# A change to a kernel

A Trainium2 kernel in Tile for eight cores. Each change is traced through the code before it is run; then its result is given, and at the end why.

## The reference

~~~python
import numpy as np
import jax
import jax.numpy as jnp
def _softmax(x, axis=-1):
    return jax.nn.softmax(x, axis=axis)
def _gelu(x):
    return jax.nn.gelu(x, approximate=True)
def _silu(x):
    return jax.nn.silu(x)
def _sigmoid(x):
    return jax.nn.sigmoid(x)
def _layernorm(x, axis=-1, eps=1e-05):
    m = jnp.mean(x, axis=axis, keepdims=True)
    v = jnp.var(x, axis=axis, keepdims=True)
    return (x - m) / jnp.sqrt(v + eps)
def _scatter_add(tgt, idx, src, axis=0):
    return tgt.at[idx].add(src)
def _segment_sum(src, seg, n):
    return jax.ops.segment_sum(src, seg, n)
kernel_name = 'mk_prb_d1_jaxref_r8_b42707'
def setup_float32(seed: int=0):
    np.random.seed(seed)
    _w = jnp.asarray
    def _L0_attn_setup():
        import jax, jax.numpy as jnp
        import numpy as np
        B, T, D, R = (4, 256, 128, 32)
        key = jax.random.key(0)
        kx, ku = jax.random.split(key)
        x = jax.random.normal(kx, (B, T, D), dtype=jnp.float32)
        U = jax.random.normal(ku, (D, R), dtype=jnp.float32) * 0.05
        return {'x': x, 'U': U}
    _L0_attn_in = _L0_attn_setup()
    def _L0_ffn_setup():
        import jax, jax.numpy as jnp
        import numpy as np
        B, S, H = (4, 256, 128)
        E, K = (8, 2)
        I_R, I_S = (4 * H, 8 * H)
        CAP_FACTOR = 1.25
        SCALE = 1.0
        key = jax.random.key(0)
        ks = jax.random.split(key, 9)
        std = 0.02
        return {'x': jax.random.normal(ks[0], (B, S, H), jnp.float32), 'router_w': std * jax.random.normal(ks[1], (E, H), jnp.float32), 'rg': std * jax.random.normal(ks[2], (E, H, I_R), jnp.float32), 'ru': std * jax.random.normal(ks[3], (E, H, I_R), jnp.float32), 'rd': std * jax.random.normal(ks[4], (E, I_R, H), jnp.float32), 'sg': std * jax.random.normal(ks[5], (H, I_S), jnp.float32), 'su': std * jax.random.normal(ks[6], (H, I_S), jnp.float32), 'sd': std * jax.random.normal(ks[7], (I_S, H), jnp.float32)}
    _L0_ffn_in = _L0_ffn_setup()
    _d = {'L0_attn_x': _L0_attn_in['x'], 'L0_attn_U': _L0_attn_in['U'], 'L0_ffn_router_w': _L0_ffn_in['router_w'], 'L0_ffn_rg': _L0_ffn_in['rg'], 'L0_ffn_ru': _L0_ffn_in['ru'], 'L0_ffn_rd': _L0_ffn_in['rd'], 'L0_ffn_sg': _L0_ffn_in['sg'], 'L0_ffn_su': _L0_ffn_in['su'], 'L0_ffn_sd': _L0_ffn_in['sd']}
    _x0 = _d['L0_attn_x']
    _d['L0_attn_x'] = jax.random.normal(jax.random.fold_in(jax.random.key(0), 1), (4, 512, 128), dtype=_x0.dtype)
    del _x0
    return _d
def reference_float32(L0_attn_x, L0_attn_U, L0_ffn_router_w, L0_ffn_rg, L0_ffn_ru, L0_ffn_rd, L0_ffn_sg, L0_ffn_su, L0_ffn_sd):
    def _L0_attn_ref(x, U):
        import jax, jax.numpy as jnp
        import numpy as np
        B, T, D, R = (4, 256, 128, 32)
        y = jnp.einsum('btd,dr->btr', x, U)
        n = jnp.sum(y * y, axis=-1)
        cross = jnp.einsum('btr,bjr->btj', y, y)
        dist_sq = n[:, :, None] + n[:, None, :] - 2.0 * cross
        attn = jax.nn.softmax(-dist_sq, axis=-1)
        return jnp.einsum('btj,bjd->btd', attn, x)
    def _L0_ffn_ref(x, router_w, rg, ru, rd, sg, su, sd):
        import jax, jax.numpy as jnp
        import numpy as np
        B, S, H = (4, 256, 128)
        E, K = (8, 2)
        I_R, I_S = (4 * H, 8 * H)
        CAP_FACTOR = 1.25
        SCALE = 1.0
        b, s, h = x.shape
        T = b * s
        capacity = max(int(CAP_FACTOR * T / E), 1)
        xf = x.reshape(T, h)
        eps = jnp.finfo(x.dtype).eps
        xn = xf * jax.lax.rsqrt(jnp.mean(xf * xf, axis=-1, keepdims=True) + eps)
        logits = xn @ router_w.T
        probs = jax.nn.softmax(logits, axis=-1)
        topk_p, topk_i = jax.lax.top_k(probs, K)
        rw = topk_p / jnp.sum(topk_p, axis=-1, keepdims=True)
        one_hot = jax.nn.one_hot(topk_i, E, dtype=x.dtype)
        mask = one_hot.sum(1)
        wdense = (one_hot * rw[..., None]).sum(1)
        sel = mask.T.astype(bool)
        order = jnp.argsort(~sel, axis=1, stable=True)
        dispatch = order[:, :capacity]
        count = sel.sum(axis=1)
        valid = (jnp.arange(capacity)[None, :] < count[:, None]).astype(x.dtype)
        xg = xf[dispatch]
        gate = jax.nn.silu(jnp.einsum('ech,ehi->eci', xg, rg))
        up = jnp.einsum('ech,ehi->eci', xg, ru)
        eout = jnp.einsum('eci,eih->ech', gate * up, rd)
        w = jnp.take_along_axis(wdense.T, dispatch, axis=1)
        contrib = eout * (w * valid)[..., None]
        routed = jnp.zeros_like(xf).at[dispatch.reshape(-1)].add(contrib.reshape(-1, h))
        shared = jax.nn.silu(x @ sg) * (x @ su) @ sd
        return shared + SCALE * routed.reshape(b, s, h)
    x = L0_attn_x
    xn = _layernorm(x, axis=-1)
    x = x + _L0_attn_ref(xn, L0_attn_U) + _L0_ffn_ref(xn, L0_ffn_router_w, L0_ffn_rg, L0_ffn_ru, L0_ffn_rd, L0_ffn_sg, L0_ffn_su, L0_ffn_sd)
    return x
_drawn_inputs = setup_float32
def setup_float32(seed=0):
    import zlib
    import numpy as np
    out = dict(_drawn_inputs(seed))
    spreads = {}
    factors = {'L0_attn_U': 8.0,
     'L0_ffn_router_w': 8.0,
     'L0_ffn_rg': 8.0,
     'L0_ffn_ru': 8.0,
     'L0_ffn_rd': 8.0,
     'L0_ffn_sg': 6.802,
     'L0_ffn_su': 6.762,
     'L0_ffn_sd': 6.765}
    for name, (base, spread) in spreads.items():
        noise = np.random.default_rng([zlib.crc32(name.encode()), seed]).standard_normal(out[name].shape)
        drawn = base * np.exp(spread * noise) if base else spread * noise
        out[name] = jnp.asarray(drawn.astype(out[name].dtype))
    for name, factor in factors.items():
        out[name] = (out[name] * factor).astype(out[name].dtype)
    return out
def setup_inputs():
    return {k: jnp.asarray(v).astype(jnp.bfloat16) for k, v in setup_float32(0).items()}
def reference(**inputs):
    out = reference_float32(**{k: v.astype(jnp.float32) for k, v in inputs.items()})
    return jax.tree.map(lambda v: v.astype(jnp.bfloat16), out)
~~~

## The kernel

This version passes the check below. Lines that stand in the diff are not repeated here, as marked.

~~~python
import concourse.bass as bass
from concourse import mybir
A = mybir.AluOpType
F = mybir.ActivationFunctionType
AX = mybir.AxisListType
# ... lines 6 to 17 stand in the diff
        "L0_ffn_rg": (("core_a", "core_b", "hbm"), None, None),
        "L0_ffn_ru": (("core_a", "core_b", "hbm"), None, None),
        "L0_ffn_rd": (("core_a", "core_b", "hbm"), None, None),
# ... lines 21 to 310 stand in the diff
~~~

## The check

Each version is built for the chip and then run in the instruction-level simulator with its race detector on. The run must end, and the outputs must be finite and agree with the reference within bounds. A version can fail by a data race, a semaphore race, a deadlock, NaN or inf, wrong values, a read of memory that it has not written, or a refusal by the build. The simulator fills memory that was never written with NaN and refuses most reads of bytes that still belong to an earlier tile. Tile gives a tile its slot at its first write; tiles of one tag take their slots in the order in which the code first writes them, while other ready work may be reordered; a deadlock over slots is found when the kernel is built.

## Change 1, to the kernel above

~~~diff
--- before.py
+++ after.py
@@ -6,12 +6,14 @@
 BF = mybir.dt.bfloat16
 FH = mybir.dt.float16
 FP = mybir.dt.float32
+ENG = mybir.EngineType
 CAP = 320
 CHUNKS = [(0, 128), (128, 128), (256, 64)]
 BIG = 512.0
 OFFMAX = 400.0
 LN_EPS = 1e-5
 RMS_EPS = 1.1920928955078125e-07
+NA = 44
 def input_shard_spec():
     return {
         "L0_attn_x": (("core_a", "core_b"), "hbm", None),
@@ -21,290 +23,337 @@
     }
 def kernel(tc, ins, outs):
     nc = tc.nc
-    x_d = ins["L0_attn_x"][:, :, :].rearrange("a (p i) h -> (a p) i h", i=2)
-    out_d = outs[0][:, :, :].flatten_outer_dims().rearrange("(r p i) h -> p r (i h)", r=8, i=2)
     with (
         tc.sbuf_pool(name="sb", bufs=1) as sb,
         tc.psum_pool(name="ps", bufs=1) as ps,
+        tc.manual_schedule(engines={ENG.PE, ENG.Activation, ENG.DVE, ENG.Pool, ENG.SP}),
     ):
-        def S(shape, dtype, name):
-            return sb.tile(shape, dtype, name=name)
-        def P(shape, dtype, name, tag, bufs):
-            return ps.tile(shape, dtype, name=name, tag=tag, bufs=bufs)
-        pid_v = nc.vector.partition_id()
-        pid_g = nc.gpsimd.partition_id()
-        pid_t = nc.tensor.partition_id()
-        x = S([128, 2, 128], BF, "x")
-        nc.sync.dma_start(out=x[:], in_=x_d)
-        rw = S([8, 128], BF, "rw")
-        nc.scalar.dma_start(out=rw[:], in_=ins["L0_ffn_router_w"][:, :])
-        u = S([128, 32], BF, "u")
-        sg = S([128, 1024], BF, "sg")
-        nc.sync.dma_start(out=sg[:], in_=ins["L0_ffn_sg"][:, :])
-        su = S([128, 1024], BF, "su")
-        nc.sync.dma_start(out=su[:], in_=ins["L0_ffn_su"][:, :])
-        rg = S([128, 512], BF, "rg")
-        nc.sync.dma_start(out=rg[:], in_=ins["L0_ffn_rg"][:, :, :].rearrange("e h i -> h (e i)"))
-        ru = S([128, 512], BF, "ru")
-        nc.sync.dma_start(out=ru[:], in_=ins["L0_ffn_ru"][:, :, :].rearrange("e h i -> h (e i)"))
-        sd = S([128, 8, 128], BF, "sd")
-        nc.sync.dma_start(out=sd[:], in_=ins["L0_ffn_sd"][:, :].rearrange("(p k) h -> p k h", k=8))
-        rd = S([128, 4, 128], BF, "rd")
-        nc.sync.dma_start(out=rd[:], in_=ins["L0_ffn_rd"][:, :, :].rearrange("e (p k) h -> p (e k) h", k=4))
-        nc.scalar.dma_start(out=u[:], in_=ins["L0_attn_U"][:, :])
-        ident = S([128, 128], BF, "ident")
-        ones_b = S([128, 128], BF, "ones_b")
-        nc.vector.memset(ones_b[:], 1.0)
-        nc.gpsimd.affine_select(out=ident[:], in_=ones_b[:], pattern=[[-1, 128]], compare_op=A.is_equal,
-                                fill=0.0, base=0, channel_multiplier=1)
-        tri_i = S([128, 128], BF, "tri_i")
-        nc.gpsimd.affine_select(out=tri_i[:], in_=ones_b[:], pattern=[[1, 128]], compare_op=A.is_ge,
-                                fill=0.0, base=0, channel_multiplier=-1)
-        tri_s = S([128, 128], BF, "tri_s")
-        nc.gpsimd.affine_select(out=tri_s[:], in_=ones_b[:], pattern=[[1, 128]], compare_op=A.is_gt,
-                                fill=0.0, base=0, channel_multiplier=-1)
-        nhalf = S([128, 4], FP, "nhalf")
-        nc.gpsimd.memset(nhalf[:], -0.5)
-        iota_c = S([128, CAP], FH, "iota_c")
-        nc.gpsimd.iota(iota_c[:], [[1, CAP]], base=int(BIG) + 1, channel_multiplier=0,
-                       allow_small_or_imprecise_dtypes=True)
-        cidx = S([128, 3], FP, "cidx")
-        nc.gpsimd.iota(cidx[:], [[128, 3]], base=int(BIG) + 1, channel_multiplier=1,
-                       allow_small_or_imprecise_dtypes=True)
-        identh = S([128, 128], FH, "identh")
-        nc.gpsimd.tensor_copy(identh[:], ident[:])
-        rmask = S([128, 16], FP, "rmask")
-        nc.vector.memset(rmask[:, 0:8], 1.0)
-        nc.vector.memset(rmask[:, 8:16], 0.0)
-        zero8 = S([128, 8], FP, "zero8")
-        nc.vector.memset(zero8[:], 0.0)
-        offs = S([128, 9], FP, "offs")
-        nc.vector.memset(offs[:, 0:1], 0.0)
-        kc = S([96, 256], BF, "kc")
-        nc.vector.memset(kc[:], -0.5)
-        nc.vector.memset(kc[0:32], 0.0)
-        ka = S([96, 512], BF, "ka")
-        nc.vector.memset(ka[:], -0.5)
-        kx = S([128, 4, 129], BF, "kx")
-        nc.vector.memset(kx[:, :, 128:129], 1.0)
-        u3 = S([128, 96], BF, "u3")
-        msg = S([128, 24], FP, "msg")
-        msg_all = S([128, 8, 24], FP, "msg_all")
-        xn = S([128, 2, 128], BF, "xn")
-        xn_all = S([128, 8, 256], BF, "xn_all")
-        eo = [S([n, 128], BF, f"eo{k}") for k, (_, n) in enumerate(CHUNKS)]
-        eo_all = [S([n, 8, 128], BF, f"eo_all{k}") for k, (_, n) in enumerate(CHUNKS)]
-        fin = S([128, 256], BF, "fin")
-        fin_all = S([128, 8, 256], BF, "fin_all")
-        shared = [msg_all[:], xn_all[:]] + [t[:] for t in eo_all] + [fin_all[:]]
-        with tc.collective(replica_groups=[list(range(8))], shared_outs=shared, sems=6) as cc:
-            s_msg, s_xn, s_e0, s_e1, s_e2, s_fin = cc.sems
-            s_e = [s_e0, s_e1, s_e2]
-            prw = P([128, 8], BF, "prw", "sm", 2)
-            nc.tensor.transpose(prw[:], rw[:], ident[0:8, 0:8])
-            rwt = S([128, 9], BF, "rwt")
-            nc.vector.tensor_copy(rwt[:, 0:8], prw[:])
-            nc.gpsimd.tensor_copy(rwt[:, 8:9], rwt[:, bass.ds(pid_g, 1)])
-            pws = P([128, 8], FP, "pws", "sm", 2)
-            nc.tensor.matmul(pws[:], lhsT=ones_b[:], rhs=rwt[:, 0:8], start=True, stop=True)
-            wsum = S([128, 8], FP, "wsum")
-            nc.scalar.copy(wsum[:], pws[:])
-            pxt = P([128, 2, 128], BF, "pxt", "sm", 2)
+        body(tc, nc, sb, ps, ins, outs)
+def body(tc, nc, sb, ps, ins, outs):
+    V, G, T, SC = nc.vector, nc.gpsimd, nc.tensor, nc.scalar
+    x_d = ins["L0_attn_x"][:, :, :].rearrange("a (p i) h -> (a p) i h", i=2)
+    out_d = outs[0][:, :, :].flatten_outer_dims().rearrange("(r p i) h -> p r (i h)", r=8, i=2)
+    def S(shape, dtype, name):
+        return sb.tile(shape, dtype, name=name)
+    def P(shape, dtype, name, tag, bufs):
+        return ps.tile(shape, dtype, name=name, tag=tag, bufs=bufs)
+    x = S([128, 2, 128], BF, "x")
+    nc.sync.dma_start(out=x[:], in_=x_d)
+    rw = S([8, 128], BF, "rw")
+    SC.dma_start(out=rw[:], in_=ins["L0_ffn_router_w"][:, :])
+    sg = S([128, 1024], BF, "sg")
+    nc.sync.dma_start(out=sg[:], in_=ins["L0_ffn_sg"][:, :])
+    su = S([128, 1024], BF, "su")
+    nc.sync.dma_start(out=su[:], in_=ins["L0_ffn_su"][:, :])
+    u = S([128, 32], BF, "u")
+    nc.sync.dma_start(out=u[:], in_=ins["L0_attn_U"][:, :])
+    rg = S([128, 512], BF, "rg")
+    nc.sync.dma_start(out=rg[:], in_=ins["L0_ffn_rg"][:, :, :].rearrange("e h i -> h (e i)"))
+    ru = S([128, 512], BF, "ru")
+    nc.sync.dma_start(out=ru[:], in_=ins["L0_ffn_ru"][:, :, :].rearrange("e h i -> h (e i)"))
+    rd = S([128, 4, 128], BF, "rd")
+    nc.sync.dma_start(out=rd[:], in_=ins["L0_ffn_rd"][:, :, :].rearrange("e (p k) h -> p (e k) h", k=4))
+    sd = S([128, 8, 128], BF, "sd")
+    nc.sync.dma_start(out=sd[:], in_=ins["L0_ffn_sd"][:, :].rearrange("(p k) h -> p k h", k=8))
+    SC.preload_act_table(F.Silu)
+    ones_b = S([128, 128], BF, "ones_b")
+    V.memset(ones_b[:], 1.0)
+    wz = S([128, 512], BF, "wz")
+    V.memset(wz[:], 0.0)
+    pid_v = V.partition_id()
+    ident = S([128, 128], BF, "ident")
+    G.affine_select(out=ident[:], in_=ones_b[:], pattern=[[-1, 128]], compare_op=A.is_equal,
+                    fill=0.0, base=0, channel_multiplier=1)
+    tri_i = S([128, 128], BF, "tri_i")
+    G.affine_select(out=tri_i[:], in_=ones_b[:], pattern=[[1, 128]], compare_op=A.is_ge,
+                    fill=0.0, base=0, channel_multiplier=-1)
+    tri_s = S([128, 128], BF, "tri_s")
+    G.affine_select(out=tri_s[:], in_=ones_b[:], pattern=[[1, 128]], compare_op=A.is_gt,
+                    fill=0.0, base=0, channel_multiplier=-1)
+    nhalf = S([128, 4], FP, "nhalf")
+    G.memset(nhalf[:], -0.5)
+    rmask = S([128, 16], FP, "rmask")
+    V.memset(rmask[:, 0:8], 1.0)
+    V.memset(rmask[:, 8:16], 0.0)
+    zero8 = S([128, 8], FP, "zero8")
+    V.memset(zero8[:], 0.0)
+    offs = S([128, 9], FP, "offs")
+    V.memset(offs[:, 0:1], 0.0)
+    kx = S([128, 4, 129], BF, "kx")
+    V.memset(kx[:, :, 128:129], 1.0)
+    iota_c = S([128, CAP], FH, "iota_c")
+    cidx = S([128, 3], FP, "cidx")
+    identh = S([128, 128], FH, "identh")
+    pwarm = P([128, 512], FP, "pwarm", "sm", 2)
+    def warm(n, cols=128):
+        for _ in range(n):
+            T.matmul(pwarm[:, 0:cols], lhsT=ones_b[:], rhs=wz[:, 0:cols], start=True, stop=True)
+    msg = S([128, 24], FP, "msg")
+    msg_all = S([128, 8, 24], FP, "msg_all")
+    xn = S([128, 2, 128], BF, "xn")
+    xn_all = S([128, 8, 256], BF, "xn_all")
+    aux = S([128, 2, NA], BF, "aux")
+    aux_all = S([128, 8, 2 * NA], BF, "aux_all")
+    eo = [S([n, 128], BF, f"eo{k}") for k, (_, n) in enumerate(CHUNKS)]
+    eo_all = [S([n, 8, 128], BF, f"eo_all{k}") for k, (_, n) in enumerate(CHUNKS)]
+    fin = S([128, 256], BF, "fin")
+    fin_all = S([128, 8, 256], BF, "fin_all")
+    V.memset(aux[:, :, 32:34], 0.5)
+    warm(4, 512)
+    shared = [msg_all[:], xn_all[:], aux_all[:]] + [t[:] for t in eo_all] + [fin_all[:]]
+    with tc.collective(replica_groups=[list(range(8))], shared_outs=shared, sems=7) as cc:
+        s_msg, s_xn, s_aux, s_e0, s_e1, s_e2, s_fin = cc.sems
+        s_e = [s_e0, s_e1, s_e2]
+        pid_g = G.partition_id()
+        pxt = P([128, 2, 128], BF, "pxt", "sm", 2)
+        for i in range(2):
+            T.transpose(pxt[:, i], x[:, i], ident[:])
+        xt = S([128, 2, 128], BF, "xt")
+        SC.copy(xt[:], pxt[:])
+        st = S([128, 2, 6], FP, "st")
+        mv = S([128, 2, 2], FP, "mv")
+        for i in range(2):
+            V.bn_stats(st[:, i], x[:, i])
+        for i in range(2):
+            V.bn_aggr(mv[:, i], st[:, i])
+        pv = S([128, 4], FP, "pv")
+        V.tensor_scalar(pv[:, 0:2], mv[:, :, 1], LN_EPS, None, A.add)
+        V.tensor_scalar(pv[:, 2:4], mv[:, :, 1], 4.0 * (1.0 + RMS_EPS), 4.0 * RMS_EPS * LN_EPS, A.mult, A.add)
+        rs = S([128, 4], FP, "rs")
+        G.tensor_tensor(rs[:], pv[:], nhalf[:], A.pow)
+        prw = P([128, 8], BF, "prw", "rt", 1)
+        T.transpose(prw[:], rw[:], ident[0:8, 0:8])
+        rwt = S([128, 8], BF, "rwt")
+        V.tensor_copy(rwt[:], prw[:])
+        warm(1)
+        pl = P([128, 3, 8], FP, "pl", "rt", 1)
+        T.matmul(pl[:, 2], lhsT=ones_b[:], rhs=rwt[:], start=True, stop=True)
+        for i in range(2):
+            T.matmul(pl[:, i], lhsT=xt[:, i], rhs=rwt[:], start=True, stop=True)
+        nws = S([128, 8], FP, "nws")
+        V.tensor_scalar(nws[:], pl[:, 2], -1.0, None, A.mult)
+        warm(6)
+        lg = S([128, 2, 8], FP, "lg")
+        m8 = S([128, 2, 8], FP, "m8")
+        for i in range(2):
+            V.scalar_tensor_tensor(lg[:, i], nws[:], mv[:, i, 0:1], pl[:, i], A.mult, A.add)
+        for i in range(2):
+            V.max(m8[:, i], lg[:, i])
+        sel = S([128, 2, 8], BF, "sel")
+        V.tensor_tensor(sel[:], lg[:], m8[:, :, 1:2].to_broadcast([128, 2, 8]), A.is_ge)
+        pp = P([128, 3, 8], FP, "pp", "rt", 1)
+        T.matmul(pp[:, 0], lhsT=tri_i[:], rhs=sel[:, 0], start=True, stop=False)
+        T.matmul(pp[:, 0], lhsT=tri_s[:], rhs=sel[:, 1], start=False, stop=True)
+        T.matmul(pp[:, 1], lhsT=tri_i[:], rhs=sel[:, 0], start=True, stop=False)
+        T.matmul(pp[:, 1], lhsT=tri_i[:], rhs=sel[:, 1], start=False, stop=True)
+        T.matmul(pp[:, 2], lhsT=ones_b[:], rhs=sel[:, 0], start=True, stop=False)
+        T.matmul(pp[:, 2], lhsT=ones_b[:], rhs=sel[:, 1], start=False, stop=True)
+        warm(4)
+        V.tensor_scalar(xn[:, 0], x[:, 0], mv[:, 0, 0:1], rs[:, 0:1], A.subtract, A.mult)
+        msg_q = msg[:, 0:16].rearrange("p (i e) -> p i e", i=2)
+        V.scalar_tensor_tensor(msg_q, pp[:, 0:2], BIG, sel[:], A.add, A.mult)
+        SC.copy(msg[:, 16:24], pp[:, 2])
+        n_msg = cc.remote_dma_broadcast_einops(msg_all[:], msg[:], remote_sem=s_msg, repeat="R p f -> S p R f")
+        V.tensor_scalar(xn[:, 1], x[:, 1], mv[:, 1, 0:1], rs[:, 1:2], A.subtract, A.mult)
+        n_xn = cc.remote_dma_broadcast_einops(xn_all[:], xn[:].rearrange("p i h -> p (i h)"),
+                                              remote_sem=s_xn, repeat="R p f -> S p R f")
+        cc.wait_inc(s_msg, n_msg, acquire=[msg_all[:]])
+        cc.wait_inc(s_xn, n_xn, acquire=[xn_all[:]])
+        pxn = P([128, 2, 128], BF, "pxn", "sm", 2)
+        for i in range(2):
+            T.transpose(pxn[:, i], xn[:, i], ident[:])
+        warm(2)
+        xnt = S([128, 256], BF, "xnt")
+        SC.copy(xnt[:], pxn[:].rearrange("p i t -> p (i t)"))
+        G.iota(iota_c[:], [[1, CAP]], base=int(BIG) + 1, channel_multiplier=0,
+               allow_small_or_imprecise_dtypes=True)
+        sm = S([128, 2], FP, "sm")
+        G.tensor_tensor(sm[:], m8[:, :, 0], m8[:, :, 1], A.add)
+        zz = S([128, 2, 8], FP, "zz")
+        for i in range(2):
+            G.tensor_scalar(zz[:, i], lg[:, i], 2.0, sm[:, i:i + 1], A.mult, A.subtract)
+        th = S([128, 2, 8], FP, "th")
+        for i in range(2):
+            SC.activation(th[:, i], zz[:, i], F.Tanh, scale=rs[:, 2 + i:3 + i])
+        G.tensor_scalar(aux[:, :, 36:44], th[:], 0.5, 0.5, A.mult, A.add)
+        py = P([128, 2, 32], FP, "py", "rt", 1)
+        for i in range(2):
+            T.matmul(py[:, i], lhsT=xnt[:, i * 128:(i + 1) * 128], rhs=u[:], start=True, stop=True)
+        SC.copy(aux[:, :, 0:32], py[:])
+        qa = S([128, 2, 34], BF, "qa")
+        ysq = S([128, 2, 32], FP, "ysq")
+        G.tensor_tensor(ysq[:], aux[:, :, 0:32], aux[:, :, 0:32], A.mult)
+        nyy = S([128, 2], FP, "nyy")
+        hs = S([128, 8, 256], BF, "hs")
+        sgs = S([128, 8, 256], BF, "sgs")
+        pus = []
+        for c in range(4):
+            pg = P([128, 2, 256], FP, f"pg{c}", "gu", 4)
+            pu = P([128, 2, 256], FP, f"pu{c}", "gu", 4)
+            pus.append(pu)
+            for j in range(2):
+                k = 2 * c + j
+                T.matmul(pg[:, j], lhsT=sg[:, k::8], rhs=xnt[:], start=True, stop=True)
+            for j in range(2):
+                k = 2 * c + j
+                T.matmul(pu[:, j], lhsT=su[:, k::8], rhs=xnt[:], start=True, stop=True)
+            SC.activation(sgs[:, 2 * c:2 * c + 2], pg[:], F.Silu)
+            if c < 2:
+                V.tensor_tensor(hs[:, 2 * c:2 * c + 2], sgs[:, 2 * c:2 * c + 2], pu[:], A.mult) if c == 0 else None
+            if c == 1:
+                break
+        def shared_mult(c):
+            V.tensor_tensor(hs[:, 2 * c:2 * c + 2], sgs[:, 2 * c:2 * c + 2], pus[c][:], A.mult)
+        V.tensor_tensor_scan(offs[:, 1:9], msg_all[:, :, bass.ds(pid_v + 16, 1)].rearrange("p r o -> p (r o)"),
+                             zero8[:], 0.0, A.add, A.add)
+        sc = S([128, 8, 2], FP, "sc")
+        for i in range(2):
+            V.scalar_tensor_tensor(
+                sc[:, :, i], offs[:, 0:8], OFFMAX,
+                msg_all[:, :, bass.ds(pid_v + 8 * i, 1)].rearrange("p r o -> p (r o)"), A.min, A.add)
+        oh = S([128, 16, CAP], BF, "oh")
+        def onehot(t):
+            V.tensor_scalar(oh[:, t], iota_c[:], sc[:, t // 2, t % 2:t % 2 + 1], None, A.is_equal)
+        for t in range(2):
+            onehot(t)
+        V.tensor_reduce(nyy[:], ysq[:], AX.X, A.add, negate=True)
+        G.tensor_copy(aux[:, :, 34:36].bitcast(FP).rearrange("p i o -> p (i o)"), nyy[:])
+        n_aux = cc.remote_dma_broadcast_einops(aux_all[:], aux[:].rearrange("p i f -> p (i f)"),
+                                               remote_sem=s_aux, repeat="R p f -> S p R f")
+        cc.wait_inc(s_aux, n_aux, acquire=[aux_all[:]])
+        G.tensor_copy(qa[:, :, 0:32], aux[:, :, 0:32])
+        G.tensor_copy(qa[:, :, 32:33].rearrange("p i o -> p (i o)"), nyy[:])
+        G.tensor_tensor(qa[:, :, 33:34].rearrange("p i o -> p (i o)"), nyy[:],
+                        qa[:, :, 32:33].rearrange("p i o -> p (i o)"), A.subtract)
+        G.tensor_copy(identh[:], ident[:])
+        own = S([128, 8, 8], FP, "own")
+        G.tensor_tensor(own[:], msg_all[:, :, 16:24].rearrange("p r e -> p e r"),
+                        rmask[:, bass.ds(8 - pid_g, 8)].unsqueeze(1).to_broadcast([128, 8, 8]), A.mult)
+        G.iota(cidx[:], [[128, 3]], base=int(BIG) + 1, channel_multiplier=1,
+               allow_small_or_imprecise_dtypes=True)
+        for t in range(2, 8):
+            onehot(t)
+        offo = S([128, 8], FP, "offo")
+        V.tensor_reduce(offo[:], own[:], AX.X, A.add)
+        gpos = S([128, 2, 8], FH, "gpos")
+        V.scalar_tensor_tensor(gpos[:], offo[:].unsqueeze(1).to_broadcast([128, 2, 8]), OFFMAX, msg_q, A.min, A.add)
+        for t in range(8, 16):
+            onehot(t)
+        pxg = P([128, CAP], FP, "pxg", "sm", 2)
+        for t in range(16):
+            T.matmul(pxg[:], lhsT=xn_all[:, t // 2, (t % 2) * 128:(t % 2 + 1) * 128], rhs=oh[:, t],
+                     start=(t == 0), stop=(t == 15))
+        xgt = S([128, CAP], BF, "xgt")
+        SC.copy(xgt[:, 0:160], pxg[:, 0:160])
+        V.tensor_copy(xgt[:, 160:320], pxg[:, 160:320])
+        wcol = S([128, 16], BF, "wcol")
+        V.tensor_copy(wcol[:].rearrange("p (r i) -> p r i", r=8),
+                      aux_all[:].rearrange("p r (i f) -> p r i f", i=2)[:, :, :, bass.ds(pid_v + 36, 1)].rearrange("p r i o -> p r (i o)"))
+        shared_mult(1)
+        kaux = S([128, 4, NA], BF, "kaux")
+        G.tensor_copy(kaux[:].rearrange("p (r i) f -> p r (i f)", r=2), aux_all[:, bass.ds((pid_g // 2) * 2, 2), :])
+        G.tensor_copy(kx[:, :, 0:128].rearrange("p (r i) h -> p r i h", r=2),
+                      xn_all[:, bass.ds((pid_g // 2) * 2, 2), :].rearrange("p r (i h) -> p r i h", i=2))
+        peg, peu = [], []
+        eg = [S([128, 4, n], BF, f"eg{k}") for k, (_, n) in enumerate(CHUNKS)]
+        eh = [S([128, 4, n], BF, f"eh{k}") for k, (_, n) in enumerate(CHUNKS)]
+        pw = P([128, 3], FP, "pw", "rt", 1)
+        wv = S([128, 3], FP, "wv")
+        pe = [None] * 3
+        def gate_up(k):
+            c0, n = CHUNKS[k]
+            peg.append(P([128, 4, n], FP, f"peg{k}", "gu", 4))
+            peu.append(P([128, 4, n], FP, f"peu{k}", "gu", 4))
+            for j in range(4):
+                T.matmul(peg[k][:, j], lhsT=rg[:, j::4], rhs=xgt[:, c0:c0 + n], start=True, stop=True)
+            for j in range(4):
+                T.matmul(peu[k][:, j], lhsT=ru[:, j::4], rhs=xgt[:, c0:c0 + n], start=True, stop=True)
+            SC.activation(eg[k][:], peg[k][:], F.Silu)
+        def down(k):
+            c0, n = CHUNKS[k]
+            for t in range(16):
+                T.matmul(pw[0:n, k:k + 1], lhsT=oh[:, t, c0:c0 + n], rhs=wcol[:, t:t + 1], start=(t == 0), stop=(t == 15))
+            V.tensor_tensor(eh[k][:], eg[k][:], peu[k][:], A.mult)
+            V.tensor_copy(wv[0:n, k:k + 1], pw[0:n, k:k + 1])
+            pe[k] = P([n, 128], FP, f"pe{k}", "sm", 2)
+            for j in range(4):
+                T.matmul(pe[k][:], lhsT=eh[k][:, j], rhs=rd[:, j], start=(j == 0), stop=(j == 3))
+        def send(k):
+            n = CHUNKS[k][1]
+            V.tensor_scalar(eo[k][:], pe[k][:], wv[0:n, k:k + 1], None, A.mult)
+            n_e = cc.remote_dma_broadcast_einops(eo_all[k][:], eo[k][:], remote_sem=s_e[k], repeat="R p f -> S p R f")
+            cc.wait_inc(s_e[k], n_e, acquire=[eo_all[k][:]])
+        gate_up(0)
+        gate_up(1)
+        down(0)
+        gate_up(2)
+        down(1)
+        send(0)
+        down(2)
+        send(1)
+        send(2)
+        for c in range(2, 4):
+            pg = P([128, 2, 256], FP, f"pg{c}", "gu", 4)
+            pu = P([128, 2, 256], FP, f"pu{c}", "gu", 4)
+            pus.append(pu)
+            for j in range(2):
+                k = 2 * c + j
+                T.matmul(pg[:, j], lhsT=sg[:, k::8], rhs=xnt[:], start=True, stop=True)
+            for j in range(2):
+                k = 2 * c + j
+                T.matmul(pu[:, j], lhsT=su[:, k::8], rhs=xnt[:], start=True, stop=True)
+            SC.activation(sgs[:, 2 * c:2 * c + 2], pg[:], F.Silu)
+            shared_mult(c) if c < len(pus) else None
+        posb = S([128, 2, 8, 128], FH, "posb")
+        for i in range(2):
+            for half in range(2):
+                pb = P([128, 4, 128], FP, f"pb{i}{half}", "gu", 4)
+                for j in range(4):
+                    e = half * 4 + j
+                    T.matmul(pb[:, j], lhsT=gpos[:, i, e:e + 1].to_broadcast([128, 128]), rhs=identh[:], start=True, stop=True)
+                SC.copy(posb[:, i, half * 4:half * 4 + 4], pb[:])
+        gk = []
+        for k, (c0, n) in enumerate(CHUNKS):
+            g = S([n, 2, 8, 128], BF, f"g{k}")
+            V.tensor_scalar(g[:].rearrange("p i e t -> p (i e t)"), posb[0:n].rearrange("p i e t -> p (i e t)"),
+                            cidx[0:n, k:k + 1], None, A.is_equal)
+            gk.append(g)
+        pkt = P([34, 512], BF, "pkt", "sm", 2)
+        for j in range(4):
+            T.transpose(pkt[:, j * 128:(j + 1) * 128], kaux[:, j, 0:34], ident[:])
+        kt = S([34, 512], BF, "kt")
+        SC.copy(kt[:], pkt[:])
+        pqt = P([34, 256], BF, "pqt", "sm", 2)
+        for i in range(2):
+            T.transpose(pqt[:, i * 128:(i + 1) * 128], qa[:, i], ident[:])
+        qt = S([34, 256], BF, "qt")
+        SC.copy(qt[:], pqt[:])
+        pr = S([128, 4, 256], BF, "pr")
+        for c in range(2):
+            psc = P([128, 2, 256], FP, f"psc{c}", "gu", 4)
+            for j in range(2):
+                kk = 2 * c + j
+                T.matmul(psc[:, j], lhsT=kt[:, kk * 128:(kk + 1) * 128], rhs=qt[:], start=True, stop=True)
+                SC.activation(pr[:, kk], psc[:, j], F.Exp, scale=2.0,
+                              bias=kaux[:, kk, 34:36].bitcast(FP))
+        base = S([128, 2, 128], FP, "base")
+        rinv = S([128, 2], FP, "rinv")
+        for i in range(2):
+            pav = P([128, 129], FP, f"pav{i}", "sm", 2)
+            for j in range(4):
+                T.matmul(pav[:], lhsT=pr[:, j, i * 128:(i + 1) * 128], rhs=kx[:, j], start=(j == 0), stop=(j == 3))
+            V.reciprocal(rinv[:, i:i + 1], pav[:, 128:129])
+            V.scalar_tensor_tensor(base[:, i], pav[:, 0:128], rinv[:, i:i + 1], x[:, i], A.mult, A.add)
+        po = [P([128, 128], FP, "po0", "rt", 1), P([128, 128], FP, "po1", "po1", 1)]
+        for i in range(2):
+            for k in range(8):
+                T.matmul(po[i][:], lhsT=hs[:, k, i * 128:(i + 1) * 128], rhs=sd[:, k], start=(k == 0), stop=False)
+        for k, (c0, n) in enumerate(CHUNKS):
             for i in range(2):
-                nc.tensor.transpose(pxt[:, i], x[:, i], ident[:])
-            xt = S([128, 2, 128], BF, "xt")
-            nc.scalar.copy(xt[:], pxt[:])
-            pl = P([128, 2, 8], FP, "pl", "sm", 2)
-            for i in range(2):
-                nc.tensor.matmul(pl[:, i], lhsT=xt[:, i], rhs=rwt[:, 0:8], start=True, stop=True)
-            st = S([128, 2, 6], FP, "st")
-            mv = S([128, 2, 2], FP, "mv")
-            for i in range(2):
-                nc.vector.bn_stats(st[:, i], x[:, i])
-            for i in range(2):
-                nc.vector.bn_aggr(mv[:, i], st[:, i])
-            ve = S([128, 2], FP, "ve")
-            nc.vector.tensor_scalar(ve[:], mv[:, :, 1], LN_EPS, None, A.add)
-            rstd = S([128, 2], FP, "rstd")
-            nc.gpsimd.tensor_tensor(rstd[:], ve[:], nhalf[:, 0:2], A.pow)
-            nmean = S([128, 2], FP, "nmean")
-            nc.vector.tensor_scalar(nmean[:], mv[:, :, 0], -1.0 / 128.0 * 128.0, None, A.mult)
-            lg = S([128, 2, 8], FP, "lg")
-            m8 = S([128, 2, 8], FP, "m8")
-            for i in range(2):
-                nc.vector.scalar_tensor_tensor(lg[:, i], wsum[:], nmean[:, i:i + 1], pl[:, i], A.mult, A.add)
-            for i in range(2):
-                nc.vector.max(m8[:, i], lg[:, i])
-            sel = S([128, 2, 8], BF, "sel")
-            nc.vector.tensor_tensor(sel[:], lg[:], m8[:, :, 1:2].to_broadcast([128, 2, 8]), A.is_ge)
-            pp = P([128, 3, 8], FP, "pp", "sm", 2)
-            nc.tensor.matmul(pp[:, 0], lhsT=tri_i[:], rhs=sel[:, 0], start=True, stop=False)
-            nc.tensor.matmul(pp[:, 0], lhsT=tri_s[:], rhs=sel[:, 1], start=False, stop=True)
-            nc.tensor.matmul(pp[:, 1], lhsT=tri_i[:], rhs=sel[:, 0], start=True, stop=False)
-            nc.tensor.matmul(pp[:, 1], lhsT=tri_i[:], rhs=sel[:, 1], start=False, stop=True)
-            nc.tensor.matmul(pp[:, 2], lhsT=ones_b[:], rhs=sel[:, 0], start=True, stop=False)
-            nc.tensor.matmul(pp[:, 2], lhsT=ones_b[:], rhs=sel[:, 1], start=False, stop=True)
-            msg_q = msg[:, 0:16].rearrange("p (i e) -> p i e", i=2)
-            nc.vector.scalar_tensor_tensor(msg_q, pp[:, 0:2], BIG, sel[:], A.add, A.mult)
-            nc.vector.tensor_copy(msg[:, 16:24], pp[:, 2])
-            n_msg = cc.remote_dma_broadcast_einops(msg_all[:], msg[:], remote_sem=s_msg, repeat="R p f -> S p R f")
-            for i in range(2):
-                nc.vector.tensor_scalar(xn[:, i], x[:, i], mv[:, i, 0:1], rstd[:, i:i + 1], A.subtract, A.mult)
-            n_xn = cc.remote_dma_broadcast_einops(xn_all[:], xn[:].rearrange("p i h -> p (i h)"),
-                                                  remote_sem=s_xn, repeat="R p f -> S p R f")
-            cc.wait_inc(s_msg, n_msg, acquire=[msg_all[:]])
-            cc.wait_inc(s_xn, n_xn, acquire=[xn_all[:]])
-            pxn = P([128, 2, 128], BF, "pxn", "sm", 2)
-            for i in range(2):
-                nc.tensor.transpose(pxn[:, i], xn[:, i], ident[:])
-            xnt = S([128, 256], BF, "xnt")
-            nc.scalar.copy(xnt[:], pxn[:].rearrange("p i t -> p (i t)"))
-            hs = S([128, 8, 256], BF, "hs")
-            sgs = S([128, 8, 256], BF, "sgs")
-            for c in range(4):
-                pg = P([128, 2, 256], FP, f"pg{c}", "gu", 4)
-                pu = P([128, 2, 256], FP, f"pu{c}", "gu", 4)
-                for j in range(2):
-                    k = 2 * c + j
-                    nc.tensor.matmul(pg[:, j], lhsT=sg[:, k::8], rhs=xnt[:], start=True, stop=True)
-                for j in range(2):
-                    k = 2 * c + j
-                    nc.tensor.matmul(pu[:, j], lhsT=su[:, k::8], rhs=xnt[:], start=True, stop=True)
-                nc.scalar.activation(sgs[:, 2 * c:2 * c + 2], pg[:], F.Silu)
-                nc.vector.tensor_tensor(hs[:, 2 * c:2 * c + 2], sgs[:, 2 * c:2 * c + 2], pu[:], A.mult)
-            nc.vector.tensor_tensor_scan(offs[:, 1:9], msg_all[:, :, bass.ds(pid_v + 16, 1)].rearrange("p r o -> p (r o)"),
-                                         zero8[:], 0.0, A.add, A.add)
-            sc = S([128, 8, 2], FP, "sc")
-            for i in range(2):
-                nc.vector.scalar_tensor_tensor(
-                    sc[:, :, i], offs[:, 0:8], OFFMAX,
-                    msg_all[:, :, bass.ds(pid_v + 8 * i, 1)].rearrange("p r o -> p (r o)"), A.min, A.add)
-            oh = S([128, 16, CAP], BF, "oh")
-            pxg = P([128, CAP], FP, "pxg", "sm", 2)
-            for r in range(8):
-                for i in range(2):
-                    t = 2 * r + i
-                    nc.vector.tensor_scalar(oh[:, t], iota_c[:], sc[:, r, i:i + 1], None, A.is_equal)
-                    nc.tensor.matmul(pxg[:], lhsT=xn_all[:, r, i * 128:(i + 1) * 128], rhs=oh[:, t],
-                                     start=(t == 0), stop=(t == 15))
-            xgt = S([128, CAP], BF, "xgt")
-            nc.scalar.copy(xgt[:], pxg[:])
-            sq = S([128, CAP], BF, "sq")
-            plg = P([128, 3, 10], FP, "plg", "sm", 2)
-            wv = S([128, 3], FP, "wv")
-            eg = [None] * 3
-            for k, (c0, n) in enumerate(CHUNKS):
-                pg = P([128, 4, n], FP, f"peg{k}", "gu", 4)
-                pu = P([128, 4, n], FP, f"peu{k}", "gu", 4)
-                for j in range(4):
-                    nc.tensor.matmul(pg[:, j], lhsT=rg[:, j::4], rhs=xgt[:, c0:c0 + n], start=True, stop=True)
-                for j in range(4):
-                    nc.tensor.matmul(pu[:, j], lhsT=ru[:, j::4], rhs=xgt[:, c0:c0 + n], start=True, stop=True)
-                eg[k] = S([128, 4, n], BF, f"eg{k}")
-                eh = S([128, 4, n], BF, f"eh{k}")
-                nc.scalar.activation(eg[k][:], pg[:], F.Silu)
-                if k == 0:
-                    nc.scalar.activation(sq[:], xgt[:], F.Square)
-                    for kk, (d0, m) in enumerate(CHUNKS):
-                        nc.tensor.matmul(plg[0:m, kk, 0:9], lhsT=xgt[:, d0:d0 + m], rhs=rwt[:], start=True, stop=True)
-                        nc.tensor.matmul(plg[0:m, kk, 9:10], lhsT=sq[:, d0:d0 + m], rhs=ones_b[:, 0:1], start=True, stop=True)
-                nc.vector.tensor_tensor(eh[:], eg[k][:], pu[:], A.mult)
-                if k == 0:
-                    lgs = S([128, 3, 10], FP, "lgs")
-                    nc.vector.tensor_copy(lgs[:, 0:2], plg[:, 0:2])
-                    nc.vector.tensor_copy(lgs[0:64, 2], plg[0:64, 2])
-                    g8 = S([128, 3, 8], FP, "g8")
-                    zz = S([128, 3], FP, "zz")
-                    ms = S([128, 3], FP, "ms")
-                    rr = S([128, 3], FP, "rr")
-                    for kk, (d0, m) in enumerate(CHUNKS):
-                        nc.vector.max(g8[0:m, kk], lgs[0:m, kk, 0:8])
-                    for lo, hi, m in ((0, 2, 128), (2, 3, 64)):
-                        nc.gpsimd.tensor_scalar(ms[0:m, lo:hi], lgs[0:m, lo:hi, 9], 1.0 / 128.0, RMS_EPS, A.mult, A.add)
-                        nc.gpsimd.tensor_tensor(rr[0:m, lo:hi], ms[0:m, lo:hi], nhalf[0:m, lo:hi], A.pow)
-                        nc.gpsimd.tensor_tensor(zz[0:m, lo:hi], lgs[0:m, lo:hi, 8], g8[0:m, lo:hi, 0], A.subtract)
-                        nc.gpsimd.tensor_tensor(zz[0:m, lo:hi], zz[0:m, lo:hi], lgs[0:m, lo:hi, 8], A.add)
-                        nc.gpsimd.tensor_tensor(zz[0:m, lo:hi], zz[0:m, lo:hi], g8[0:m, lo:hi, 1], A.subtract)
-                        nc.gpsimd.tensor_tensor(zz[0:m, lo:hi], zz[0:m, lo:hi], rr[0:m, lo:hi], A.mult)
-                        nc.scalar.activation(wv[0:m, lo:hi], zz[0:m, lo:hi], F.Tanh, scale=0.5)
-                        nc.gpsimd.tensor_scalar(wv[0:m, lo:hi], wv[0:m, lo:hi], 0.5, 0.5, A.mult, A.add)
-                pe = P([n, 128], FP, f"pe{k}", "sm", 2)
-                for j in range(4):
-                    nc.tensor.matmul(pe[:], lhsT=eh[:, j], rhs=rd[:, j], start=(j == 0), stop=(j == 3))
-                nc.scalar.activation(eo[k][:], pe[:], F.Copy, scale=wv[0:n, k:k + 1])
-                n_e = cc.remote_dma_broadcast_einops(eo_all[k][:], eo[k][:], remote_sem=s_e[k], repeat="R p f -> S p R f")
-                cc.wait_inc(s_e[k], n_e, acquire=[eo_all[k][:]])
-            nc.gpsimd.tensor_copy(u3[:].rearrange("p (c r) -> p c r", c=3), u[:].unsqueeze(1).to_broadcast([128, 3, 32]))
-            kxn = S([128, 512], BF, "kxn")
-            nc.gpsimd.tensor_copy(kxn[:].rearrange("p (r f) -> p r f", r=2), xn_all[:, bass.ds((pid_g // 2) * 2, 2), :])
-            nc.gpsimd.tensor_copy(kx[:, :, 0:128], kxn[:].rearrange("p (k h) -> p k h", k=4))
-            pkt = P([128, 512], BF, "pkt", "sm", 2)
-            for j in range(4):
-                nc.tensor.transpose(pkt[:, j * 128:(j + 1) * 128], kxn[:, j * 128:(j + 1) * 128], ident[:])
-            kxt = S([128, 512], BF, "kxt")
-            nc.scalar.copy(kxt[:], pkt[:])
-            def aug(dst, src, n, tg):
-                py = P([96, n], FP, f"py{tg}", "sm", 2)
-                nc.tensor.matmul(py[:], lhsT=u3[:], rhs=src, start=True, stop=True)
-                nc.scalar.copy(dst, py[:])
-                sqy = S([96, n], FP, f"sqy{tg}")
-                nc.gpsimd.tensor_tensor(sqy[32:64], dst[32:64], dst[32:64], A.mult)
-                nc.gpsimd.tensor_tensor(sqy[64:96], dst[64:96], dst[64:96], A.mult)
-                nc.gpsimd.tensor_copy(dst[32:64], sqy[32:64])
-                nc.gpsimd.tensor_copy(dst[64:96], sqy[64:96])
-                nc.gpsimd.tensor_tensor(dst[64:96], sqy[64:96], dst[64:96], A.subtract)
-            qk = S([96, 256], BF, "qk")
-            kk_ = S([96, 512], BF, "kk")
-            aug(kk_[:], kxt[:], 512, "k")
-            aug(qk[:], xnt[:], 256, "q")
-            nc.gpsimd.tensor_copy(ka[0:32], kk_[0:32])
-            pr = S([128, 4, 256], BF, "pr")
-            for c in range(2):
-                psc = P([128, 2, 256], FP, f"psc{c}", "gu", 4)
-                for j in range(2):
-                    ks = slice((2 * c + j) * 128, (2 * c + j + 1) * 128)
-                    nc.tensor.matmul(psc[:, j], lhsT=ka[:, ks], rhs=qk[:], start=True, stop=False)
-                    nc.tensor.matmul(psc[:, j], lhsT=kk_[:, ks], rhs=kc[:], start=False, stop=True)
-                nc.scalar.activation(pr[:, 2 * c:2 * c + 2], psc[:], F.Exp, scale=2.0)
-            base = S([128, 2, 128], FP, "base")
-            rinv = S([128, 2], FP, "rinv")
-            for i in range(2):
-                pav = P([128, 129], FP, f"pav{i}", "sm", 2)
-                for j in range(4):
-                    nc.tensor.matmul(pav[:], lhsT=pr[:, j, i * 128:(i + 1) * 128], rhs=kx[:, j], start=(j == 0), stop=(j == 3))
-                nc.vector.reciprocal(rinv[:, i:i + 1], pav[:, 128:129])
-                nc.vector.scalar_tensor_tensor(base[:, i], pav[:, 0:128], rinv[:, i:i + 1], x[:, i], A.mult, A.add)
-            own = S([128, 8, 8], FP, "own")
-            nc.gpsimd.tensor_tensor(own[:], msg_all[:, :, 16:24].rearrange("p r e -> p e r"),
-                                    rmask[:, bass.ds(8 - pid_g, 8)].unsqueeze(1).to_broadcast([128, 8, 8]), A.mult)
-            offo = S([128, 8], FP, "offo")
-            nc.vector.tensor_reduce(offo[:], own[:], AX.X, A.add)
-            gpos = S([128, 2, 8], FH, "gpos")
-            nc.vector.scalar_tensor_tensor(gpos[:], offo[:].unsqueeze(1).to_broadcast([128, 2, 8]), OFFMAX, msg_q, A.min, A.add)
-            posb = S([128, 2, 8, 128], FH, "posb")
-            for i in range(2):
-                for half in range(2):
-                    pb = P([128, 4, 128], FP, f"pb{i}{half}", "gu", 4)
-                    for j in range(4):
-                        e = half * 4 + j
-                        nc.tensor.matmul(pb[:, j], lhsT=gpos[:, i, e:e + 1].to_broadcast([128, 128]), rhs=identh[:], start=True, stop=True)
-                    nc.scalar.copy(posb[:, i, half * 4:half * 4 + 4], pb[:])
-            gk = []
-            for k, (c0, n) in enumerate(CHUNKS):
-                g = S([n, 2, 8, 128], BF, f"g{k}")
-                nc.vector.tensor_scalar(g[:].rearrange("p i e t -> p (i e t)"), posb[0:n].rearrange("p i e t -> p (i e t)"),
-                                        cidx[0:n, k:k + 1], None, A.is_equal)
-                gk.append(g)
-            po = [P([128, 128], FP, f"po{i}", f"po{i}", 1) for i in range(2)]
-            for i in range(2):
-                for k in range(8):
-                    nc.tensor.matmul(po[i][:], lhsT=hs[:, k, i * 128:(i + 1) * 128], rhs=sd[:, k], start=(k == 0), stop=False)
-            for k, (c0, n) in enumerate(CHUNKS):
-                for i in range(2):
-                    for e in range(8):
-                        nc.tensor.matmul(po[i][:], lhsT=gk[k][:, i, e], rhs=eo_all[k][:, e], start=False, stop=(k == 2 and e == 7))
-            for i in range(2):
-                nc.vector.tensor_tensor(fin[:, i * 128:(i + 1) * 128], base[:, i], po[i][:], A.add)
-            n_f = cc.remote_dma_broadcast_einops(fin_all[:], fin[:], remote_sem=s_fin, repeat="R p f -> S p R f")
-            cc.wait_inc(s_fin, n_f, acquire=[fin_all[:]])
-        nc.sync.dma_start(out=out_d, in_=fin_all[:])
+                for e in range(8):
+                    T.matmul(po[i][:], lhsT=gk[k][:, i, e], rhs=eo_all[k][:, e], start=False, stop=(k == 2 and e == 7))
+        for i in range(2):
+            V.tensor_tensor(fin[:, i * 128:(i + 1) * 128], base[:, i], po[i][:], A.add)
+        n_f = cc.remote_dma_broadcast_einops(fin_all[:], fin[:], remote_sem=s_fin, repeat="R p f -> S p R f")
+        cc.wait_inc(s_fin, n_f, acquire=[fin_all[:]])
+    nc.sync.dma_start(out=out_d, in_=fin_all[:])
~~~

### Trace

1. Hunks in order.
- Constants: `ENG` and `NA = 44` are added.
- `tc.manual_schedule` over five engines is added, and the body moves into `body`.
- Loads: same tensors, other order. `wz`, `pwarm` (tag "sm") and `warm` are new; `kc`, `ka`, `u3` go.
- `aux`/`aux_all` [128,2,44]/[128,8,88] BF join `shared`; `sems=7` with `s_aux`.
- Front: `rs` replaces `rstd`; `prw`, `pl`, `pp`, `py`, `pw`, `po0` use tag "rt" with one slot.
- Router weight: `zz`, `th`, `aux[:, :, 36:44]`, `wcol`, `pw`, `wv` replace the path through `plg`.
- Shared FFN: pairs 0 and 1 early, 2 and 3 late. Experts are split into `gate_up`, `down`, `send`.
- Attention: 34-row `kt`/`qt` and an exp bias replace `aug`.

2. PSUM size. "sm" takes 2 banks, "rt" 1, "gu" 4, "po1" 1, which makes 8, all there are. The largest tiles are `pwarm` [128,512] FP and `peg0` [128,4,128] FP, 2048 bytes each, one bank. The space closes.

3. Tag "sm". First writes go `pwarm`, `pxt`, `pxn`, `pxg`, `pe0`, `pe1`, `pe2`, `pkt`, `pqt`, `pav0`, `pav1`. Can `pxn` get a slot? `pwarm` is still written by `warm(2)` after the `pxn` transposes on the same PE queue, so taking `pwarm`'s slot would hang. `pxt` however is released by `SC.copy(xt[:], pxt[:])`, whose only producers are earlier transposes. A slot from the free pool is therefore `pxt`'s. Only a strict rotation would hang, and slots are taken from a free pool. After `warm(2)`, `pwarm` is free for `pxg`. `pe2` follows `send(0)`, which holds the last read of `pe0`, because the calls go `down(1)`, `send(0)`, `down(2)`.

4. Tag "rt". `prw` ends with `V.tensor_copy(rwt...)`, before `pl`. `pl` ends with the `lg` operations, before `sel`, which `pp` needs anyway. `pp` ends with `msg_q` and the `msg[:, 16:24]` copy; `py` follows. `py` ends with the copy into `aux`; `pw` follows in `down(0)`. `pw` ends with the `wv` copy in `down(2)`, and `po0` comes after. No reader of an old tile stands behind the next tile's first write on one queue.

5. Tag "gu", four slots: `pg0`, `pu0`, `pg1`, `pu1`, then `peg0`, `peu0`, `peg1`, `peu1`. The loop breaks at c=1 with `pu1` unread. Does `peu1` then wait on a read written later? `shared_mult(1)` is written before `gate_up(0)`, so no. `peg2`/`peu2` need the `eg[0]` Silu and the `eh[0]` product; `down(0)` precedes `gate_up(2)`. `pg2`/`pu2` need `peg1`/`peu1`, read by `down(1)`; `pg3`/`pu3` need `peg2`/`peu2`, read by `down(2)`. At c=2, `len(pus)` is 3, at c=3 it is 4, so both products run and `hs[:, 0:8]` is complete.

6. Cross-queue order with in-order engines. Pool: `msg` send, `xn` send, their waits, `iota_c`, `sm`, `zz`, the weight part of `aux`, `ysq`, then the `nyy` copy. The last needs V's `nyy`, which stands behind the scan, `sc` and `onehot(0..1)`; these need `msg_all` and `iota_c`, both earlier on Pool if the waits are there. `ysq` needs `py`, copied by ACT before the Silus. V's `offo` needs Pool's `own`, after the `s_aux` wait; every core sends `aux` before that wait, without using another core's `aux`. V's `wcol` then needs `aux_all`. No cycle appears. The engine on which `wait_inc` runs is not printed, but either placement follows this order.

7. Bytes of `aux` before its broadcast. Columns 0:32 come from ACT, 32:34 from memset 0.5, 34:36 from the Pool copy of `nyy`, 36:44 from Pool. All 44 are written. The FP view starts at byte 68, row step 88, so the second row is at 156; all are multiples of 4. In `kaux` the offsets are kk*88+68, aligned too. `kaux[:, kk, 34:36].bitcast(FP)` is [128,1], a legal bias pointer.

8. Other first reads. `iota_c` is written before `onehot`, `identh` before `pb`, `cidx` before `g`, `qa` 0:34 by three Pool operations, `kx` by memset and copy, `offs` by memset and scan. `pw[0:64, 2]` is the only part of column 2 read. `rwt` has lost column 8, and no reader of that column remains.

9. Operands. Pool touches `m8`, `lg`, `th`, `aux`, `nyy`, `msg_all`, all SBUF. Each V operation with a PSUM input has one such tensor: `pl`, `pp`, `pu`, `peu`, `pe`, `pav`. Index `pid_v + 36` reaches 43 of 44. `wcol` is ordered (r i), which equals t. `kt` and `qt` have 34 rows starting at 0.

10. Could `pw` lose sums to a second `start=True` in its bank? The columns' groups run one after another, each finished before the next. The Trainium skill's PSUM page says a first matmul clears bits, not data, so finished columns stay. The same holds for `psc[:, 0]` while `psc[:, 1]` starts. V reading `pw` column k beside PE writing k+1, or ACT and V reading halves of `pxg`, is one tensor's bank touched by two engines, which Tile serializes.

11. Values, router. The logit is lg/sqrt(v(1+R)+RL). `rs[:, 2:4]` is the inverse root of 4 times that radicand, hence half the scale. `zz` = 2lg - (m1+m2), and 0.5*tanh+0.5 gives sigmoid(l_e - l_other), the renormalized top-two weight. `nws` times mean plus `pl` repeats the old `lg` with the sign moved. The matmul of `oh` with `wcol` picks one weight per capacity slot; an empty slot gets 0, and its `xgt` row is 0.

12. Values, attention. The product is y_k·y_q + 0.5*(hi+lo) with hi+lo = -n_q. Scale 2 and bias -n_k give 2y·y - n_q - n_k, the negative squared distance. `nyy` comes from the bf16 y that also enters the product, so the diagonal is near zero and no row sum vanishes. `pr[:, kk]` is [keys, queries], the layout `pav` needs.

13. Names `preload_act_table`, `negate=True` and `manual_schedule` appear without their definitions; their signatures cannot be judged from these lines.

14. Weighing. The riskiest new access is `pxn`'s first write while `pwarm` lives; `SC.copy(xt[:], pxt[:])` frees the other slot first. `aux` and the three single-slot chains close as well. No fault is left, so a pass is forecast, with slot policy and builder names as the remaining doubt.

Verdict before the run: it passes the check (chance of passing: 77 in 100).

### Result

The version produced NaN or inf.

~~~text
concourse.bass_interp.WorkerFailure: Worker process crashed during simulation: 1 (exit code 1), 4 (exit code 1), 6 (exit code 1), 7 (exit code 1), 8 (exit code 1)
Worker 1 raised bass_rust.NonfiniteError: aux_152 has 2 nan elements, 0.01775568181818182%
(The other workers' errors are in this exception's `raised`, and on stderr.)
~~~

## Trying a fix

The message says that worker 1's `aux` holds 2 NaN elements, 0.01775568% of 11264, which is 128*88: the whole tile counted as BF. A NaN in `py` would spread over 32 columns, and one in `rs` over 8 weights. The new line `G.tensor_copy(aux[:, :, 34:36].bitcast(FP)...)` instead stores each fp32 `nyy` as two BF elements. Its low 16 bits are arbitrary; an all-ones exponent field with a nonzero mantissa reads as NaN, about one in 256. With 256 values per core, a few NaNs on most cores fit the five failed workers. `aux_all` and `kaux` carry the same bits. One repair is to send finite BF values of enough precision. A rounded value and its remainder, as `qa` already uses, fit the same two columns; their fp32 sum becomes the bias.

~~~diff
--- before.py
+++ after.py
@@ -218,5 +218,6 @@
             onehot(t)
         V.tensor_reduce(nyy[:], ysq[:], AX.X, A.add, negate=True)
-        G.tensor_copy(aux[:, :, 34:36].bitcast(FP).rearrange("p i o -> p (i o)"), nyy[:])
+        G.tensor_copy(aux[:, :, 34], nyy[:])
+        G.tensor_tensor(aux[:, :, 35], nyy[:], aux[:, :, 34], A.subtract)
         n_aux = cc.remote_dma_broadcast_einops(aux_all[:], aux[:].rearrange("p i f -> p (i f)"),
                                                remote_sem=s_aux, repeat="R p f -> S p R f")
@@ -253,4 +254,6 @@
         kaux = S([128, 4, NA], BF, "kaux")
         G.tensor_copy(kaux[:].rearrange("p (r i) f -> p r (i f)", r=2), aux_all[:, bass.ds((pid_g // 2) * 2, 2), :])
+        kn = S([128, 4], FP, "kn")
+        G.tensor_tensor(kn[:], kaux[:, :, 34], kaux[:, :, 35], A.add)
         G.tensor_copy(kx[:, :, 0:128].rearrange("p (r i) h -> p r i h", r=2),
                       xn_all[:, bass.ds((pid_g // 2) * 2, 2), :].rearrange("p r (i h) -> p r i h", i=2))
@@ -336,5 +339,5 @@
                 T.matmul(psc[:, j], lhsT=kt[:, kk * 128:(kk + 1) * 128], rhs=qt[:], start=True, stop=True)
                 SC.activation(pr[:, kk], psc[:, j], F.Exp, scale=2.0,
-                              bias=kaux[:, kk, 34:36].bitcast(FP))
+                              bias=kn[:, kk:kk + 1])
         base = S([128, 2, 128], FP, "base")
         rinv = S([128, 2], FP, "rinv")
~~~

Columns 34 and 35 now hold ordinary finite numbers, so `aux`, `aux_all` and `kaux` keep no raw fp32 halves. The pair keeps about 16 significant bits, the precision `qa` already has, so the exponent shifts by only a few thousandths. `NA` and the counts of `s_aux` stay; `kn` holds 16 bytes per partition. Both new Pool operations follow their inputs in queue order. The rest of attention and the final sums have not yet been shown to run, and a hidden fault there is the main doubt. Chance of passing: 86 in 100.

The patched version passed the check.

The run confirms that `aux`, `aux_all` and `kaux` pass once the sum travels as two finite bf16 values; it was not run on a chip. The patch only quiets the finiteness check: the halves it removes were used on no path as bf16 numbers. It gives up the exact fp32 bias, for one more Pool operation before the send and one after it. No run tested a hunk alone.

"A NaN in `py` would spread over 32 columns" is too strong: a single bad element of `py` stays in its column, while a single NaN in `xnt` fills the 32 columns of that token's row. "A few NaNs on most cores" should be about one expected per core.

## Why change 1 failed

The deciding rule, a finiteness check in the tile's own dtype where the tile is handled in that dtype, comes from the message: what is handled as bf16 has to be finite as bf16 on the way, not only in the outputs. The message names no instruction; likely it is the copy of `nyy` or the broadcast reading `aux`.

Before the change the lines were safe because `aug` kept the squares as bf16 values and no fp32 word lay in a bf16 tile.

On a chip nothing shown is harmed: the sums are finite where they are used as the bias, and only the checker objects.

The trace in hindsight. Step 7 went wrong. It held the right line and asked only whether bytes were written and aligned: "All 44 are written" and "a legal bias pointer". It assumed that a `bitcast` write leaves a bf16 tile with acceptable contents. The declaration of `aux` as `BF`, the `.bitcast(FP)` store and the broadcast of `aux[:]` without a bitcast were all printed. Under such a check, 2048 low halves over eight cores at 1 pattern in 256 made a NaN or inf nearly certain.

Step 12 looked only at the fp32 value of `nyy`. Step 14's "No fault is left" falls with step 7, and so does its claim that `aux` closes. Its "three single-slot chains" is a miscount: "sm" has two slots and "gu" four, so of the three chains traced only "rt" has one. In step 1, only `aux_all` joins `shared`; `aux` does not.

Step 6 left open where `wait_inc` runs. By default it executes nothing and holds no engine; later accesses to the `acquire=` buffers wait. Its finding of no cycle is unaffected. Step 5 names the wrong reader for two tiles: `peg1` and `peg2` are read last by the Silus in `gate_up(1)` and `gate_up(2)`, and `down` reads only `peu1` and `peu2`; the order still closes. Step 9's list of PSUM inputs to V leaves out `prw`, `pxg`, `pw` and `po`, each the only PSUM tensor of its operation. In step 11 an empty slot is a column of `xgt`, not a row. The bank totals, the slot order of steps 3 to 5 and offsets 68 and 156 recount correctly. The patched version passed, so no second fault showed.

To carry over. When a change packs fp32 words into a bf16 tile through a bitcast, check what the low halves look like as bf16 wherever the tile is handled in its own dtype. Sending a rounded bf16 value and its bf16 remainder, and adding them in fp32 at the receiver, passed here.
